# A change to a kernel

A Trainium2 kernel in raw Bass. Each change is traced through the code before it is run; then its result is given, and at the end why.

## The inputs

From the reference program:

~~~python
kernel_name = 'mk_metaformer_d2_conv_nchw256_7f2a2e'
~~~

The reference program's inputs, by name, type and shape:

~~~text
x: float32 [2, 256, 48, 48]
L0_conv_w_qkv: float32 [768, 256]
L0_conv_w_lepe: float32 [256, 1, 3, 3]
L0_conv_b_lepe: float32 [256]
L0_conv_w_proj: float32 [256, 256]
L0_conv_b_proj: float32 [256]
L0_ffn_Wr: float32 [256, 8]
L0_ffn_br: float32 [8]
L0_ffn_ln_g: float32 [8, 256]
L0_ffn_ln_b: float32 [8, 256]
L0_ffn_W1: float32 [8, 256, 1024]
L0_ffn_b1: float32 [8, 1024]
L0_ffn_W2: float32 [8, 1024, 256]
L0_ffn_b2: float32 [8, 256]
L1_conv_Wq: float32 [256, 256]
L1_conv_Wk: float32 [256, 256]
L1_conv_Wv: float32 [256, 256]
L1_conv_Wout: float32 [256, 768]
L1_conv_bout: float32 [256]
L1_ffn_router_w: float32 [8, 256]
L1_ffn_w1: float32 [8, 256, 256]
L1_ffn_b1: float32 [8, 256]
L1_ffn_w2: float32 [8, 256, 256]
L1_ffn_b2: float32 [8, 256]
~~~

## The kernel

This version passes the check below. Parts that the changes do not touch are left out, as marked.

~~~python
from contextlib import ExitStack
import concourse.bass as bass
from concourse import mybir
F32 = mybir.dt.float32
F16 = mybir.dt.float16
ALU = mybir.AluOpType
ACT = mybir.ActivationFunctionType
AX = mybir.AxisListType
ds = bass.ds
P = 128
B, C, HW = 2, 256, 48
N = HW * HW
T = B * N
CT = C // P
HEADS, HD = 8, 32
CH = 8 * HW
NCH = T // CH
QC = N // CH
KT = N // P
# ... lines 20 to 22 left out
SCALE = float(HD) ** -0.5
E = 8
WINDOWS = (48, 24, 12)
PADK = 3 * HD + 1
class Core:
    def __init__(self, nc, keep):
        self.nc, self.keep, self.n, self.phase = nc, keep, 0, []
    def sem(self, name):
        self.n += 1
        self.phase.append(self.nc.alloc_semaphore(name=f"{name}_{self.n}"))
        return self.phase[-1]
    def block(self):
        with self.nc.Block() as block:
            @block.sync
            def _(sp):
                for sem in self.phase:
                    sp.sem_inc(sem, 1)
# ... lines 40 to 46 left out
        for sem in self.phase:
            self.nc.release_semaphore(sem)
        self.phase.clear()
    def sb(self, ctx, name, shape, dt=F32):
        self.n += 1
        return ctx.enter_context(self.nc.sbuf_tensor(f"{name}_{self.n}", shape, dt))
    def ps(self, ctx, name, shape, dt=F32):
# ... lines 54 to 61 left out
def layer_norm(core, src, hi, lo, norm_const, eps_tile, whole=None, add_back=False):
    nc = core.nc
    mean_ones, var_rows, row_spread = norm_const
    with ExitStack() as ctx:
# ... lines 66 to 74 left out
        spreaded, norm_ready, hi_ready, lo_ready, back_ready = (
            core.sem(n) for n in ("spreaded", "norm_ready", "hi_ready", "lo_ready", "back_ready"))
# ... lines 77 to 80 left out
        def _(pe):
            def variance(c):
                pe.wait_ge(square_ready, c + 1 + 1)
                for k in range(CT):
                    mm = pe.matmul(var_ps[0:32, 0:CH], var_rows[:, c], square[:, c % 2, k, :],
                                   start=c == 0 and k == 0, stop=c == NCH - 1 and k == CT - 1)
                mm.then_inc(var_ready, 1)
            for c in range(NCH):
                if c >= 2:
                    pe.wait_ge(centred_ready, c - 1 + 1)
                for k in range(CT):
                    mm = pe.matmul(mean_ps[:, c % 2, 0:CH], mean_ones[:], src[:, k, chunk[c]],
                                   start=k == 0, stop=k == CT - 1)
                mm.then_inc(mean_ready, 1)
# ... lines 95 to 98 left out
            for c in range(NCH):
                if c >= 4:
                    pe.wait_ge(norm_ready, c - 3 + 1)
                pe.matmul(rstd_ps[:, c % 4, 0:CH], row_spread[:, c], rstd[:], start=True, stop=True).then_inc(spreaded, 1)
        @block.vector
        def _(dve):
# ... lines 105 to 115 left out
            for c in range(NCH):
                dve.wait_ge(spreaded, c + 1 + 1)
# ... lines 118 to 170 left out
def project(core, xh, xl, wqk, wv, qk_dram, v_dram, v_cm, sigmoid, k_tok=None):
# ... lines 172 to 174 left out
    with ExitStack() as ctx:
# ... lines 176 to 198 left out
        def _(pe):
            with pe.Fori(0, NCH) as c:
                chunk = ds(c * CH, CH)
                for m in range(4):
                    pe.wait_ge(lo_ready, 4 * c + 1)
                    for k in range(CT):
                        w = ds((m * CT + k) * P, P)
                        mm = split_matmul(pe, qk_ps[:, m, 0:CH], wqk_hi[:, w], wqk_lo[:, w],
                                          xh[:, k, chunk], xl[:, k, chunk], k == 0, k == CT - 1)
                    mm.then_inc(qk_made, 1)
                if v_cm is not None:
                    for m in range(CT):
                        pe.wait_ge(vcm_taken, 2 * c + 1)
                        for k in range(CT):
                            mm = split_matmul(pe, v_ps[:, m, 0:CH], wv_hi[:, k, m * P:(m + 1) * P],
                                              wv_lo[:, k, m * P:(m + 1) * P], xh[:, k, chunk], xl[:, k, chunk],
                                              k == 0, k == CT - 1)
                        mm.then_inc(vcm_made, 1)
                if k_tok is not None:
                    for t in range(SUB):
                        pe.wait_ge(kt_gated, 2 * c + 1)
                        out = v_ps[:, t // 2, (t % 2) * C:(t % 2 + 1) * C].rearrange("p (m c) -> p m c", m=CT)
                        tok = ds(c * CH + t * P, P)
                        for k in range(CT):
# ... lines 223 to 225 left out
                            mm = pe.matmul(out, xh[:, k, tok], half[1], start=False, stop=k == CT - 1)
                        mm.then_inc(kt_made, 1)
                for t in range(SUB):
                    pe.wait_ge(vt_taken, 2 * c + 1)
                    out = vt_ps[:, t // 2, (t % 2) * C:(t % 2 + 1) * C]
                    tok = ds(c * CH + t * P, P)
                    for k in range(CT):
                        pe.matmul(out, xh[:, k, tok], wv_hi[:, k, :], start=k == 0, stop=False)
                        pe.matmul(out, xl[:, k, tok], wv_hi[:, k, :], start=False, stop=False)
                        mm = pe.matmul(out, xh[:, k, tok], wv_lo[:, k, :], start=False, stop=k == CT - 1)
                    mm.then_inc(vt_made, 1)
        @block.scalar
        def _(act):
            with act.Fori(0, NCH // 2) as i:
                for b in range(2):
# ... lines 241 to 252 left out
                    if v_cm is not None:
                        for m in range(CT):
                            act.wait_ge(vcm_made, 2 * c + m + 2)
                            act.activation(v_cm[:, m, ds(c * CH, CH)], v_ps[:, m, 0:CH],
                                           ACT.Copy).then_inc(vcm_taken, 1)
                    if k_tok is not None:
# ... lines 259 to 264 left out
                        act.activation(k_tok[0][:, ds(c * SUB, SUB), :], k_gate[:, b], ACT.Copy).then_inc(kt_hi, 1)
# ... lines 266 to 269 left out
        def _(dve):
            with dve.Fori(0, NCH // 2) as i:
                for b in range(2):
# ... lines 273 to 282 left out
                    if sigmoid:
# ... lines 284 to 286 left out
                        dve.tensor_reduce(v_ss[:], v_sq[:].rearrange("p t (h d) -> p t h d", h=HEADS), AX.X,
# ... lines 288 to 294 left out
                        dve.tensor_tensor(heads, heads,
                                          v_inv[:].rearrange("p t h -> p (t h)").unsqueeze(2).broadcast_to([P, SUB * HEADS, HD]),
                                          ALU.mult).then_inc(v_ready, 1)
        @block.gpsimd
        def _(pool):
            if k_tok is not None:
                with pool.Fori(0, NCH // 2) as i:
                    for b in range(2):
                        c = 2 * i + b
                        pool.wait_ge(kt_hi, c + 2)
                        pool.tensor_tensor(k_tok[1][:, ds(c * SUB, SUB), :], k_gate[:, b],
                                           k_tok[0][:, ds(c * SUB, SUB), :], ALU.subtract).then_inc(kt_lo, 1)
        @block.sync
        def _(sp):
            with sp.Fori(0, NCH // 2) as i:
                for b in range(2):
                    c = 2 * i + b
                    chunk = ds(c * CH, CH)
# ... lines 313 to 319 left out
                        sp.wait_ge(vt_taken, 2 * c + 2 + 1)
                    sp.dma_start(v_dram[chunk, :].rearrange("(t p) c -> p t c", p=P), v_tok[:, b]).then_inc(v_stored[b], 16)
            for b in range(2):
                for s in (hi_stored[b], lo_stored[b], v_stored[b]):
# ... lines 324 to 333 stand in the diff
        qs = [core.sb(ctx, "qs", [PADK, 2, N], F16) for _ in range(2)]
# ... lines 335 to 345 stand in the diff
        tap_one = core.sb(ctx, "tap_one", [P, N])
        s_ps = [core.ps(ctx, "s_ps", [P, 2, 512]) for _ in range(2)]
        m_ps = core.ps(ctx, "m_ps", [P, 2, 512])
        acc_ps = core.ps(ctx, "acc_ps", [P, 512])
        t_ps = core.ps(ctx, "t_ps", [P, 512])
        names = ("const_in", "ones_set", "scored", "weighed", "valued", "acc_taken", "den_taken", "inverted", "spreaded",
                 "out_done", "row_ready", "turned", "neg_ready", "tap_step", "tap_added")
        (const_in, ones_set, scored, weighed, valued, acc_taken, den_taken, inverted, spreaded,
         out_done, row_ready, turned, neg_ready, tap_step, tap_added) = (core.sem(n) for n in names)
# ... lines 355 to 362 stand in the diff
        HEAD0, REST = 16 * 6, 16 * 7
        def upto(g, k, each, more):
            return g * (2 * each) + (k * each + more + 1)
        def halves(b):
            return (0, 64) if b == 0 else (64, 0)
        @block.sync
        def _(sp):
            def load(g, b):
                tok = ds(g % B * N, N)
                for h in range(2):
                    row = (g // B * 4 + 2 * b + h) * HD
                    for dst, first, order in ((qs[b], 0, (0, 0, 1)), (ks[b], C, (0, 1, 0))):
                        for part, half in enumerate(order):
                            sp.dma_start(dst[part * HD:(part + 1) * HD, h, :],
                                         qk_dram[half, ds(first + row, HD), tok]).then_inc((head0_in if h == 0 else rest_in)[b], 16)
                sp.dma_start(vs[b][:], v_dram[tok, ds((g // B * 4 + 2 * b) * HD, 2 * HD)].rearrange(
                    "(t p) c -> p t c", p=P)).then_inc(rest_in[b], 16)
            def place_max(g, b):
# ... lines 381 to 386 stand in the diff
            load(0, 1)
            place_max(0, 0)
            with sp.Fori(0, GROUPS - 1) as g:
                place_max(g, 1)
                sp.wait_ge(valued, (2 * g + 1) * UNITS + 1)
                load(g + 1, 0)
                place_max(g + 1, 0)
                sp.wait_ge(valued, (2 * g + 2) * UNITS + 1)
# ... lines 395 to 397 left out
        def _(pe):
            def scores(g, k, qc, b, kt):
                if not (isinstance(g, int) and g == k == qc == 0 and kt < 2):
                    pe.wait_ge(weighed, upto(g, k, UNITS, qc * KT + kt - 1))
                for h in range(2):
# ... lines 403 to 414 stand in the diff
                    if qc == 0:
                        pe.wait_ge(den_taken, upto(g, b, 1, 0))
                pe.wait_ge(weighed, upto(g, b, UNITS, qc * KT + kt + 1))
                num, low = halves(b)
# ... lines 419 to 424 stand in the diff
                mm.then_inc(valued, 1)
            def spread(g, k, b, qc):
# ... lines 427 to 433 stand in the diff
                pe.matmul(t_ps[0:2 * KT, 0:P], row_max[:].rearrange("p h t -> p (h t)"), ident[:],
                          start=True, stop=True).then_inc(turned, 1)
            def second_pass(g, b, first, last):
                for qc in range(QC):
                    before, h, tile, counts = max_schedule(qc)
                    step = 0
                    for kt in range(KT):
                        if kt < KT - 1:
                            scores(g, b, qc, b, kt + 1)
                        elif qc < QC - 1:
                            scores(g, b, qc + 1, b, 0)
# ... lines 445 to 460 stand in the diff
                        if kt == 9 and qc == QC - 1 and not last:
                            pe.wait_ge(out_done, upto(g, b, QC, 0) if not first else 1)
                            turn_max(g, b + 1)
            pe.wait_ge(const_in, 32 + 1)
# ... lines 465 to 479 stand in the diff
            second_pass(0, 0, True, False)
            second_pass(0, 1, False, False)
            with pe.Fori(1, GROUPS - 1) as g:
                second_pass(g, 0, False, False)
                second_pass(g, 1, False, False)
            second_pass(GROUPS - 1, 0, False, False)
            second_pass(GROUPS - 1, 1, False, True)
# ... lines 487 to 493 stand in the diff
                act.wait_ge(scored, chunk * KT + kt + 2)
                if not (isinstance(chunk, int) and chunk == 0 and kt < 3):
                    act.wait_ge(valued, chunk * KT + kt - 1)
                act.activation(prob[:, kt % 3], s_ps[kt % 2][:, :, 0:CH], ACT.Exp, scale=SCALE).then_inc(weighed, 1)
            def take(g, b, qc):
                num, low = halves(b)
                act.wait_ge(valued, ((2 * g + b) * QC + qc + 1) * KT + 1)
                act.activation(out_cm[num:num + 64, ds(g * N + qc * CH, CH)], acc_ps[num:num + 64, 0:CH],
                               ACT.Copy).then_inc(acc_taken, 1)
            def take_den(g, b):
                num, low = halves(b)
                act.wait_ge(inverted, 2 * g + b + 1)
                act.activation(den[low:low + 64, :], acc_ps[low:low + 64, 0:CH], ACT.Copy).then_inc(den_taken, 1)
            def pair_steps(g, b, last):
                chunk = (2 * g + b) * QC
                with act.Fori(0, QC - 1) as qc:
                    weigh(chunk + qc + 1, 0)
                    take(g, b, qc)
                    for kt in range(1, KT):
# ... lines 513 to 517 left out
                if not last:
                    for kt in range(1, KT):
                        weigh(chunk + QC, kt)
            for kt in range(KT):
# ... lines 522 to 526 left out
            pair_steps(GROUPS - 1, 1, True)
        @block.vector
        def _(dve):
            for b in range(2):
                dve.memset(ks[b][3 * HD:PADK, :, :], 1.0).then_inc(ones_set, 1)
# ... lines 532 to 544 stand in the diff
                dve.wait_ge(max_placed[1 - b], 32 * (g + b) + 1)
                dve.tensor_scalar(neg_max[:], t_ps[0:2 * KT, 0:P], -1.0, None, ALU.mult).then_inc(neg_ready, 1)
            def invert(g, b):
                num, low = halves(b)
                dve.wait_ge(den_taken, 2 * g + b + 2)
                dve.wait_ge(spreaded, (2 * g + b) * QC + 1)
                dve.reciprocal(rden[low:low + 64, :], den[low:low + 64, :]).then_inc(inverted, 1)
            def divide(g, b, qc):
                num, low = halves(b)
                dve.wait_ge(spreaded, upto(g, b, QC, qc + 1))
                dve.wait_ge(acc_taken, upto(g, b, QC, qc + 1))
                part = out_cm[num:num + 64, ds(g * N + qc * CH, CH)]
                dve.tensor_tensor(part, part, t_ps[num:num + 64, 0:CH], ALU.mult).then_inc(out_done, 1)
            def pair_steps(g, b, first, last):
                before_g = g - 1 + b
                if not first:
                    invert(before_g, 1 - b)
                for qc in range(QC):
                    before, h, tile, counts = max_schedule(qc)
# ... lines 564 to 570 stand in the diff
                if not last:
                    max_rows(g + b, 1 - b)
            banks = (m_ps, s_ps[0], s_ps[1])
# ... lines 574 to 580 stand in the diff
            with dve.Fori(1, GROUPS - 1) as g:
                pair_steps(g, 0, False, False)
                pair_steps(g, 1, False, False)
            pair_steps(GROUPS - 1, 0, False, False)
# ... lines 585 to 589 left out
        def _(pool):
            centre = [(0, 0)] + [(dy, dx) for dy in (-1, 0, 1) for dx in (-1, 0, 1) if (dy, dx) != (0, 0)]
            steps = 2 * len(centre)
            for g in range(GROUPS):
# ... lines 594 to 618 left out
                part = out_cm[:, g * N:(g + 1) * N]
                pool.tensor_tensor(part, part, tap_sum[:], ALU.add).then_inc(tap_added, 1)
# ... lines 621 to 636 left out
def window_steps(qc):
    parts = [window_parts(w) for w in WINDOWS]
    steps = []
    for kt in range(KT):
# ... lines 641 to 645 left out
def window_norms(core, qk_dram, k_tok, masks, mask_dram, head_sum_dram, rden):
# ... lines 647 to 650 left out
    W = len(WINDOWS)
    with ExitStack() as ctx:
# ... lines 653 to 664 left out
        def _(sp):
            sp.dma_start(masks[:], mask_dram).then_inc(const_in, 16)
            sp.dma_start(head_sum[:], head_sum_dram).then_inc(const_in, 16)
            with sp.Fori(0, NCH) as c:
                for m in range(CT):
                    sp.wait_ge(q_whole, CT * c + 1)
                    for half in range(2):
                        sp.dma_start(q_half[:, m, half], qk_dram[half, m * P:(m + 1) * P, ds(c * CH, CH)]).then_inc(q_in[m], 16)
        @block.tensor
        def _(pe):
# ... lines 675 to 680 left out
            for image in range(B):
                for qc in range(QC):
                    c = image * QC + qc
                    for m in range(CT):
                        for w in range(W):
                            pe.wait_ge(multiplied, CT * W * c + 1)
                            steps = [s for s in window_steps(qc) if w in s[2]]
                            for n, (kt, key, _) in enumerate(steps):
                                r0, r1 = parts[w][key] if n else (0, CH // HW)
                                cols = slice(r0 * HW, r1 * HW)
                                for half in range(2):
                                    mm = pe.matmul(box_ps[:, m * W + w, cols],
                                                   k_tok[half][:, image * KT + kt, m * P:(m + 1) * P],
                                                   masks[:, slots[w, key], cols], start=n == 0 and half == 0,
                                                   stop=n == len(steps) - 1 and half == 1)
                            mm.then_inc(boxed, 1)
# ... lines 697 to 701 left out
        def _(pool):
            pool.memset(rden[:], 0.0).then_inc(cleared, 1)
        @block.vector
        def _(dve):
            dve.wait_ge(cleared, 1 + 1)
            with dve.Fori(0, NCH) as c:
# ... lines 708 to 720 left out
                dve.reciprocal(rden[0:ROWS, ds(c * CH, CH)], den[:]).then_inc(inverted, 1)
POOL_COST = 1.9
def window_attention(core, qk_dram, v_dram, masks, o_dram):
    nc = core.nc
    W = len(WINDOWS)
    parts = [window_parts(w) for w in WINDOWS]
    slots = window_slots()
    plan = [(qc, *step) for qc in range(QC) for step in window_steps(qc)]
# ... lines 729 to 739 left out
    RING = 4
    mine = {who: [m for m in range(M) if on_pool[m] == who] for who in (False, True)}
    with ExitStack() as ctx:
        qs = [core.sb(ctx, "qs", [3 * HD, 2, N], F16) for _ in range(2)]
        ks = [core.sb(ctx, "ks", [3 * HD, 2, N], F16) for _ in range(2)]
        vs = [core.sb(ctx, "vs", [P, KT, 2 * HD]) for _ in range(2)]
# ... lines 746 to 756 left out
        def done_by(who, step):
            return sum(1 for m in mine[who] if items[m][0] <= step)
# ... lines 759 to 761 left out
        def _(sp):
            def load(g, b):
                tok = ds(g % B * N, N)
                for h in range(2):
                    row = (g // B * 4 + 2 * b + h) * HD
                    for dst, first, order in ((qs[b], 0, (0, 0, 1)), (ks[b], C, (0, 1, 0))):
                        for part, half in enumerate(order):
                            sp.dma_start(dst[part * HD:(part + 1) * HD, h, :],
                                         qk_dram[half, ds(first + row, HD), tok]).then_inc(loaded[b], 16)
                sp.dma_start(vs[b][:], v_dram[tok, ds((g // B * 4 + 2 * b) * HD, 2 * HD)].rearrange(
                    "(t p) c -> p t c", p=P)).then_inc(loaded[b], 16)
            def store(g, b):
                with sp.Fori(0, QC) as qc:
                    for w in range(W):
                        sp.wait_ge(taken, W * ((2 * g + b) * QC + qc) + w + 2)
                        sp.dma_start(o_dram[w, ds((g // B * 4 + 2 * b) * HD, 2 * HD), ds(g % B * N + qc * CH, CH)],
                                     result[lane(w):lane(w) + 2 * HD, w]).then_inc(stored[w], 16)
# ... lines 779 to 789 left out
        def _(pe):
            def scores(pair, n, b):
                qc, kt, _, _ = plan[n]
                pe.wait_ge(copied, pair * S + (n - 1 if n >= 2 else 0) + 1)
                for h in range(2):
                    mm = pe.matmul(s_ps[n % 2][:, h, 0:CH], ks[b][:, h, kt * P:(kt + 1) * P],
                                   qs[b][:, h, qc * CH:(qc + 1) * CH], start=True, stop=True)
                mm.then_inc(scored, 1)
            def values(pair, b):
                scores(pair, 0, b)
                scores(pair, 1, b)
                for m, (n, w) in enumerate(items):
# ... lines 802 to 809 left out
                    for h in range(2):
                        mm = pe.matmul(acc_ps[lane(w) + h * HD:lane(w) + (h + 1) * HD, w, cols],
                                       vs[b][:, kt, h * HD:(h + 1) * HD],
                                       kept[who][:, index % RING, h, cols], start=first_of[m], stop=last_of[m])
                    mm.then_inc(valued, 1)
# ... lines 815 to 819 left out
        def _(act):
            with act.Fori(0, PAIRS) as pair:
                def take(qc):
                    for w in range(W):
# ... lines 824 to 826 left out
                        lanes = slice(lane(w), lane(w) + 2 * HD)
# ... lines 828 to 836 left out
        def mask_items(engine, who, sem):
            with engine.Fori(0, PAIRS) as pair:
                for index, m in enumerate(mine[who]):
                    n, w = items[m]
                    engine.wait_ge(copied, pair * S + n + 2)
                    before = mine[who][index - RING] + 1 if index >= RING else 0
                    engine.wait_ge(valued, pair * M + before + 1)
# ... lines 844 to 854 left out
def project_out(core, x_cm, weight, bias, tiles, o_cm=None, o_dram=None, rden=None, spread=None, fetch=()):
    nc = core.nc
    scaled_too = o_dram is not None
    with ExitStack() as ctx:
# ... lines 859 to 861 left out
        made, added, spreaded, scaled, const_in = (
            core.sem(n) for n in ("made", "added", "spreaded", "scaled", "const_in"))
# ... lines 864 to 866 left out
        def _(sp):
            for dst, src in fetch:
                sp.dma_start(dst[:], src).then_inc(const_in, 16)
            if scaled_too:
                with sp.Fori(0, NCH // 2) as i:
                    for b in range(2):
                        sp.wait_ge(made, 4 * i + 1)
                        sp.dma_start(stage[:, b], o_dram[:, ds((2 * i + b) * CH, CH)].rearrange(
                            "(k p) t -> p k t", p=P)).then_inc(fetched[b], 16)
        @block.tensor
        def _(pe):
            if fetch:
                pe.wait_ge(const_in, 16 * len(fetch) + 1)
            with pe.Fori(0, NCH // 2) as i:
                for b in range(2):
                    chunk = ds((2 * i + b) * CH, CH)
                    if scaled_too:
                        for k in range(tiles):
                            pe.wait_ge(scaled, (2 * i + b) * tiles + k - 1) if b or k >= 3 else \
                                pe.wait_ge(scaled, 2 * i * tiles + 1)
                            pe.matmul(r_ps[:, k % 3, 0:CH], spread[:, k], rden[:, chunk],
                                      start=True, stop=True).then_inc(spreaded, 1)
                        pe.wait_ge(scaled, (2 * i + b + 1) * tiles + 1)
                    for m in range(CT):
                        pe.wait_ge(added, 4 * i + 1)
                        for k in range(tiles):
                            src = stage[:, b, k] if scaled_too else o_cm[:, k, chunk]
                            mm = pe.matmul(y_ps[:, 2 * b + m, 0:CH], weight[:, k, m * P:(m + 1) * P], src,
                                           start=k == 0, stop=k == tiles - 1)
                        mm.then_inc(made, 1)
        @block.vector
        def _(dve):
            with dve.Fori(0, NCH // 2) as i:
                for b in range(2):
                    if scaled_too:
                        dve.wait_ge(fetched[b], 16 * (i + 1) + 1)
                        for k in range(tiles):
                            dve.wait_ge(spreaded, (2 * i + b) * tiles + k + 2)
                            dve.tensor_tensor(stage[:, b, k], stage[:, b, k], r_ps[:, k % 3, 0:CH],
                                              ALU.mult).then_inc(scaled, 1)
                    for m in range(CT):
                        dve.wait_ge(made, 4 * i + 2 * b + m + 2)
                        x = x_cm[:, m, ds((2 * i + b) * CH, CH)]
                        dve.scalar_tensor_tensor(out=x, in0=y_ps[:, 2 * b + m, 0:CH], scalar=bias[:, m:m + 1], in1=x,
                                                 op0=ALU.add, op1=ALU.add).then_inc(added, 1)
def route(core, th, tl, wr, br, comb, iota):
    nc = core.nc
    wr_hi, wr_lo = wr
    with ExitStack() as ctx:
# ... lines 916 to 918 left out
        top, index, total, rest = (core.sb(ctx, n, small) for n in ("top", "index", "total", "rest"))
        l_ps = core.ps(ctx, "l_ps", [P, 512])
        made, step, exped = core.sem("made"), core.sem("step"), core.sem("exped")
# ... lines 922 to 925 left out
        def _(pe):
            with pe.Fori(0, TT) as t:
                out = l_ps[:, ds(t * E, E)]
                tok = ds(t * P, P)
                for k in range(CT):
                    pe.matmul(out, th[:, k, tok], wr_hi[:, k, :], start=k == 0, stop=False)
                    pe.matmul(out, tl[:, k, tok], wr_hi[:, k, :], start=False, stop=False)
                    mm = pe.matmul(out, th[:, k, tok], wr_lo[:, k, :], start=False, stop=k == CT - 1)
                mm.then_inc(made, 1)
        @block.scalar
        def _(act):
            act.wait_ge(step, 3 + 1)
            act.activation(prob[:], work[:], ACT.Exp).then_inc(exped, 1)
        @block.vector
        def _(dve):
            count = 0
            def then(ins):
                nonlocal count
                count += 1
                ins.then_inc(step, 1)
                dve.wait_ge(step, count + 1)
# ... lines 947 to 974 left out
def experts(core, x_cm, xh, xl, comb, w1, b1, w2, b2, hidden, ident, one, ln_g=None, ln_b=None):
    nc = core.nc
    MT = hidden // P
    HR = 4
# ... lines 979 to 981 left out
    with ExitStack() as outer:
        acc = core.sb(outer, "acc", [P, TT, C])
        with ExitStack() as ctx:
# ... lines 985 to 1043 left out
            def _(pe):
                if norm:
                    pe.wait_ge(small_in, 48 + 1)
                def bias_products(e):
                    pe.wait_ge(w_in, 32 * (e + 1) + 1)
                    pe.wait_ge(bias_ready, e + 1)
                    for m in range(MT):
                        for k in range(CT):
                            mm = pe.matmul(bias_ps[:, m:m + 1], w1_in[:, k, m * P:(m + 1) * P],
                                           b_all[:, ds(e, 1), k], start=k == 0, stop=k == CT - 1)
                    mm.then_inc(bias_made, 1)
                if norm:
                    bias_products(0)
                def hidden_products(b, e, j, s):
                    c = e * NCH + 2 * j + s
                    chunk = ds((2 * j + s) * CH, CH)
                    for m in range(MT):
                        pe.wait_ge(h_ready, 2 * MT * (e * (NCH // 2) + j) + 1) if s * MT + m < HR else \
                            pe.wait_ge(h_ready, c * MT + m + 2 - HR)
                        for k in range(CT):
                            mm = split_matmul(pe, h_ps[:, m % HR, 0:CH] if MT >= HR else h_ps[:, s * MT + m, 0:CH],
                                              w1s[b][0][:, k, m * P:(m + 1) * P], w1s[b][1][:, k, m * P:(m + 1) * P],
                                              xh[:, k, chunk], xl[:, k, chunk], k == 0, k == CT - 1)
                        mm.then_inc(h_made, 1)
                def output_products(b, e, j, s):
                    c = e * NCH + 2 * j + s
                    pe.wait_ge(h_split, (c + 1) * MT + 1)
                    for t in range(SUB):
                        pe.wait_ge(y_taken, c * SUB + 1)
                        tok = slice(t * P, (t + 1) * P)
                        for m in range(MT):
                            pe.matmul(y_ps[:, t, 0:C], hh[:, s, m, tok], w2s[b][0][:, m, :], start=m == 0, stop=False)
                            pe.matmul(y_ps[:, t, 0:C], hl[:, s, m, tok], w2s[b][0][:, m, :], start=False, stop=False)
                            mm = pe.matmul(y_ps[:, t, 0:C], hh[:, s, m, tok], w2s[b][1][:, m, :],
                                           start=False, stop=m == MT - 1)
                        mm.then_inc(y_made[s], 1)
# ... lines 1080 to 1103 left out
            def _(act):
                act.wait_ge(small_in, (48 if norm else 16) + 1)
                with act.Fori(0, E // 2) as i:
                    for b in range(2):
                        e = 2 * i + b
                        act.wait_ge(bias_ready, e + 2)
                        with act.Fori(0, NCH // 2) as j:
                            for s in range(2):
                                c = e * NCH + 2 * j + s
                                for m in range(MT):
# ... lines 1114 to 1116 left out
                                    bank = h_ps[:, m % HR, 0:CH] if MT >= HR else h_ps[:, s * MT + m, 0:CH]
                                    act.activation(h32[:, m % 2], bank, ACT.Gelu,
# ... lines 1119 to 1124 left out
            def _(dve):
# ... lines 1126 to 1128 left out
                def bias(e, half):
                    b1_one = b1_all[:, ds(e, 1), :].rearrange("p e m -> p (e m)")
# ... lines 1131 to 1141 left out
                def add_output(e, j, s):
                    for t in range(SUB):
                        dve.wait_ge(y_made[s], SUB * (e * (NCH // 2) + j) + t + 2)
                        tile = ds((2 * j + s) * SUB + t, 1)
                        weight = comb[:, tile, ds(e, 1)].rearrange("p t e -> p (t e)")
# ... lines 1147 to 1174 left out
def add_tokens(core, x_cm, acc, ident, comb, b2):
    nc = core.nc
    with ExitStack() as ctx:
# ... lines 1178 to 1181 left out
        t_ps = core.ps(ctx, "t_ps", [P, 2, CT, 512])
# ... lines 1183 to 1192 left out
        def _(act):
            with act.Fori(0, NCH // 2) as i:
                for b in range(2):
                    act.wait_ge(turned, 2 * i + 1)
                    act.activation(stage[:, b], acc[:, ds((2 * i + b) * SUB, SUB), :], ACT.Copy).then_inc(staged, 1)
# ... lines 1198 to 1206 left out
        def _(pe):
            pe.wait_ge(b2_in, 16 + 1)
            with pe.Fori(0, NCH // 2) as i:
                for b in range(2):
                    pe.wait_ge(weighed, 2 * i + b + 2)
                    pe.wait_ge(w_ready, 2 * i + 1)
                    for t in range(SUB):
                        mm = pe.transpose(w_ps[:, b, t * P:(t + 1) * P], weights[:, b, t], ident[:])
                    mm.then_inc(w_turned, 1)
                for b in range(2):
# ... lines 1217 to 1219 left out
                    for k in range(CT):
                        pe.matmul(t_ps[:, b, k, 0:CH], b2_rows[:, k * P:(k + 1) * P], turned_weights[:, b],
                                  start=True, stop=False)
                        for t in range(SUB):
                            mm = pe.matmul(t_ps[:, b, k, t * P:(t + 1) * P], stage[:, b, t, k * P:(k + 1) * P], ident[:],
                                           start=False, stop=t == SUB - 1)
                    mm.then_inc(turned, 1)
        @block.vector
        def _(dve):
            dve.wait_ge(cleared, 2 + 1)
            with dve.Fori(0, NCH // 2) as i:
                for b in range(2):
                    dve.wait_ge(w_turned, 2 * i + 1)
                    dve.tensor_copy(weights[:, b, :, 0:E], comb[:, ds((2 * i + b) * SUB, SUB), :]).then_inc(weighed, 1)
                for b in range(2):
                    dve.wait_ge(turned, 2 * i + b + 2)
                    x = x_cm[:, :, ds((2 * i + b) * CH, CH)]
                    dve.tensor_tensor(x, t_ps[:, b, :, 0:CH], x, ALU.add).then_inc(added, 1)
def metaformer(nc, ins, out):
    with ExitStack() as keep:
        core = Core(nc, keep)
# ... lines 1241 to 1245 left out
        ones32 = core.sb(keep, "ones32", [P, HD])
# ... lines 1247 to 1288 left out
        with ExitStack() as ctx:
# ... lines 1290 to 1303 left out
            softmax_attention(core, qk_dram, v_dram, v_cm, small["w_tap"], small["b_tap"], out_cm, ident,
                              ins["den_ones"], ins["den_spread"])
# ... lines 1306 to 1321 left out
        with ExitStack() as ctx:
            rden = core.sb(ctx, "rden", [P, T])
            with ExitStack() as windows:
                masks = core.sb(windows, "masks", [P, len(window_slots()), CH], F16)
                with ExitStack() as tokens:
# ... lines 1327 to 1335 left out
                    window_norms(core, qk_dram, k_tok, masks, ins["masks"], ins["head_sum"], rden)
# ... lines 1337 to 1341 left out
            project_out(core, x_cm, w_out, small["b_out"], 3 * CT, o_dram=o_dram.rearrange("w c t -> (w c) t"),
                        rden=rden, spread=spread, fetch=((w_out, ins["w_out"]), (spread, ins["head_spread"])))
# ... lines 1344 to 1362 left out
def window_masks(np):
    tiles = []
    for w in WINDOWS:
        for delta, sub in window_parts(w):
            key = sub * P + np.arange(P)
            query = np.arange(CH)
# ... lines 1369 to 1371 left out
            tiles.append(seen.astype(np.float16))
    return np.ascontiguousarray(np.stack(tiles, 1))
def kernel(**inputs):
    import numpy as np
    import concourse.bacc as bacc
    from concourse.bass_utils import run_bass_kernel_spmd as run
    a = {k: np.asarray(v) for k, v in inputs.items()}
    def tiled(w):
        return np.ascontiguousarray(w.reshape(-1, P, w.shape[1]).transpose(1, 0, 2))
    def by_channel(v):
        return np.ascontiguousarray(np.moveaxis(v.reshape(*v.shape[:-1], -1, P), -1, 0))
    def by_tile(q, k):
        both = np.concatenate([q, k], 1).reshape(CT, P, 4, P)
        return np.ascontiguousarray(both.transpose(1, 2, 0, 3).reshape(P, 4 * CT * P))
    head_sum = np.zeros((P, 3 * CT, 3 * HEADS), np.float32)
    for k in range(3 * CT):
        for p in range(P):
            head_sum[p, k, (k * P + p) // HD] = 1.0
    head_spread = np.zeros((P, 3 * CT, P), np.float32)
    head_spread[:3 * HEADS] = head_sum.transpose(2, 1, 0)
    var_rows, row_spread = np.zeros((P, NCH, 32), np.float32), np.zeros((32, NCH, P), np.float32)
    for c in range(NCH):
# ... lines 1394 to 1406 stand in the diff
        "x": a["x"].reshape(B, C, N),
        "w_qk0": by_tile(q0, k0), "w_v0": tiled(v0),
        "w_proj": tiled(a["L0_conv_w_proj"].T), "L0_conv_b_proj": by_channel(a["L0_conv_b_proj"]),
        "L0_conv_w_lepe": tiled(a["L0_conv_w_lepe"].reshape(C, 9)), "L0_conv_b_lepe": by_channel(a["L0_conv_b_lepe"]),
# ... lines 1411 to 1414 left out
        "var_rows": var_rows, "row_spread": row_spread, "den_ones": den_ones, "den_spread": den_spread,
        "masks": window_masks(np), "head_sum": head_sum, "head_spread": head_spread,
# ... lines 1417 to 1420 left out
    arrays = {k: np.ascontiguousarray(v) for k, v in arrays.items()}
    nc = bacc.Bacc("TRN2", target_bir_lowering=False, num_devices=1)
    ins = {k: nc.dram_tensor(f"in_{k}", v.shape, mybir.dt.from_np(v.dtype), kind="ExternalInput").ap()
# ... lines 1424 to 1428 left out
~~~

## The check

Each version is built for the chip and then run in the instruction-level simulator with its race detector on. The run must end, and the outputs must be finite and agree with the reference within bounds. A version can fail by a data race, a semaphore race, a deadlock, NaN or inf, wrong values, a read of memory that it has not written, or a refusal by the build. The simulator fills memory that was never written with NaN and refuses most reads of bytes that still belong to an earlier tile.

## Change 1, to the kernel above

~~~diff
--- before.py
+++ after.py
@@ -324,10 +324,10 @@
                     sp.wait_ge(s, 16 * (NCH // 2) + 1)
 def max_schedule(qc):
     if qc == 0:
-        return 0, 0, 0, [0] * 6 + [1] * 12
+        return 0, 0, 0, [0] * 6 + [2] * 12
     if qc == QC - 1:
-        return 96, 1, 14, [2, 1] * 4 + [0] * 10
-    return 12 + 21 * (qc - 1), (qc - 1) // 2, (4 + 7 * (qc - 1)) % KT, [2 if kt % 6 == 5 else 1 for kt in range(KT)]
+        return 24 + 42 * (QC - 2), 1, 14, [3] * 8 + [0] * 10
+    return 24 + 42 * (qc - 1), (qc - 1) // 2, (4 + 7 * (qc - 1)) % KT, [3 if kt % 3 == 2 else 2 for kt in range(KT)]
 def softmax_attention(core, qk_dram, v_dram, v_cm, w_tap, b_tap, out_cm, ident, den_ones_dram, den_spread_dram):
     nc = core.nc
     with ExitStack() as ctx:
@@ -335,11 +335,11 @@
         ks = [core.sb(ctx, "ks", [PADK, 2, N], F16) for _ in range(2)]
         vs = [core.sb(ctx, "vs", [P, KT, 2 * HD]) for _ in range(2)]
         prob = core.sb(ctx, "prob", [P, 3, 2, CH])
-        part_max = core.sb(ctx, "part_max", [P, 2, KT, 3])
+        part_max = core.sb(ctx, "part_max", [P, 2, KT, QC])
         row_max = core.sb(ctx, "row_max", [P, 2, KT])
         neg_max = core.sb(ctx, "neg_max", [2 * KT, P], F16)
         den_ones = core.sb(ctx, "den_ones", [P, QC, HD])
-        den_spread = core.sb(ctx, "den_spread", [P, 2, QC, P])
+        den_spread = core.sb(ctx, "den_spread", [P, QC, P])
         den = core.sb(ctx, "den", [P, CH])
         rden = core.sb(ctx, "rden", [P, CH])
         tap_sum = core.sb(ctx, "tap_sum", [P, N])
@@ -355,8 +355,9 @@
         head0_in = [core.sem("head0_in") for _ in range(2)]
         rest_in = [core.sem("rest_in") for _ in range(2)]
         max_placed = [core.sem("max_placed") for _ in range(2)]
-        m_scored = [core.sem("m_scored") for _ in range(2)]
-        m_taken = [core.sem("m_taken") for _ in range(2)]
+        m_scored = [[core.sem("m_scored") for _ in range(2)] for _ in range(2)]
+        m_taken = [[core.sem("m_taken") for _ in range(2)] for _ in range(2)]
+        first_scored, first_taken = core.sem("first_scored"), core.sem("first_taken")
         block = ctx.enter_context(core.block())
         UNITS = QC * KT
         GROUPS = PAIRS // 2
@@ -381,6 +382,8 @@
                 sp.wait_ge(neg_ready, 2 * g + b + 2)
                 for h in range(2):
                     sp.dma_start(qs[b][3 * HD:PADK, h, :], neg_max[h * KT:(h + 1) * KT, :]).then_inc(max_placed[b], 16)
+            for sem in (*m_scored[0], *m_taken[0]):
+                sp.sem_inc(sem, UNITS)
             load(0, 0)
             sp.dma_start(den_ones[:], den_ones_dram).then_inc(const_in, 16)
             sp.dma_start(den_spread[:], den_spread_dram).then_inc(const_in, 16)
@@ -403,12 +406,9 @@
                     mm = pe.matmul(s_ps[kt % 2][:, h, 0:CH], ks[b][:, h, kt * P:(kt + 1) * P],
                                    qs[b][:, h, qc * CH:(qc + 1) * CH], start=True, stop=True)
                 mm.then_inc(scored, 1)
-            def max_products(banks, b, h, tile, third):
-                for j in range(2):
-                    mm = pe.matmul(banks[:, j, 0:CH], qs[b][0:3 * HD, h, ds(tile * P, P)],
-                                   ks[b][0:3 * HD, h, (2 * third + j) * CH:(2 * third + j + 1) * CH],
-                                   start=True, stop=True)
-                mm.then_inc(m_scored[b], 1)
+            def max_products(bank, b, h, tile, part):
+                return pe.matmul(bank[:, 0:CH], qs[b][0:3 * HD, h, ds(tile * P, P)],
+                                 ks[b][0:3 * HD, h, part * CH:(part + 1) * CH], start=True, stop=True)
             def values(g, qc, b, kt):
                 if kt == 0:
                     pe.wait_ge(acc_taken, upto(g, b, QC, qc))
@@ -419,6 +419,8 @@
                 for h in range(2):
                     pe.matmul(acc_ps[num + h * HD:num + (h + 1) * HD, 0:CH], vs[b][:, kt, h * HD:(h + 1) * HD],
                               prob[:, kt % 3, h], start=kt == 0, stop=kt == KT - 1)
+            def weight_sums(qc, b, kt):
+                num, low = halves(b)
                 for h in range(2):
                     mm = pe.matmul(acc_ps[low + h * HD:low + (h + 1) * HD, 0:CH], den_ones[:, qc],
                                    prob[:, kt % 3, h], start=qc == 0 and kt == 0, stop=qc == QC - 1 and kt == KT - 1)
@@ -427,7 +429,7 @@
                 pe.wait_ge(inverted, upto(g, k, 1, 1))
                 pe.wait_ge(out_done, upto(g, k, QC, qc))
                 pe.wait_ge(neg_ready, upto(g, k, 1, 2))
-                pe.matmul(t_ps[:, 0:CH], den_spread[:, b, qc], rden[:], start=True, stop=True).then_inc(spreaded, 1)
+                pe.matmul(t_ps[:, 0:CH], den_spread[:, qc], rden[:], start=True, stop=True).then_inc(spreaded, 1)
             def turn_max(g, k):
                 pe.wait_ge(row_ready, upto(g, k, 1, 1))
                 pe.wait_ge(neg_ready, upto(g, k, 1, 0))
@@ -445,16 +447,20 @@
                         elif not last:
                             pe.wait_ge(max_placed[1 - b], 32 * g + (32 * (b + 1) + 1))
                             scores(g, b + 1, 0, 1 - b, 0)
-                        for turn in range(2):
+                        for turn in range(3):
                             if turn == 1:
                                 values(g, qc, b, kt)
+                            if turn == 2:
+                                weight_sums(qc, b, kt)
                             if not last and turn < counts[kt]:
                                 if step == 0 and qc == 0:
                                     pe.wait_ge(head0_in[1 - b], HEAD0 * (g + 1 + b) + 1)
                                 if step == 0 and qc == 3:
                                     pe.wait_ge(rest_in[1 - b], REST * (g + 1 + b) + 1)
-                                pe.wait_ge(m_taken[1 - b], g * UNITS + (b * UNITS + before + step + 1))
-                                max_products(m_ps, 1 - b, h, tile + step // 3, step % 3)
+                                j, count = step % 2, (before + step) // 2
+                                pe.wait_ge(m_taken[1 - b][j], g * UNITS + (b * UNITS + count + 1))
+                                max_products(m_ps[:, j], 1 - b, h, tile + step // QC, step % QC).then_inc(
+                                    m_scored[1 - b][j], 1)
                                 step += 1
                         if kt == (3 if qc == QC - 1 else 9) and not first:
                             spread(g, b - 1, 1 - b, qc)
@@ -465,15 +471,19 @@
             pe.wait_ge(ones_set, 4 + 1)
             pe.wait_ge(head0_in[0], HEAD0 + 1)
             banks = (m_ps, s_ps[0], s_ps[1])
+            def first_products(h, tile, third):
+                for j in range(2):
+                    mm = max_products(banks[third][:, j], 0, h, tile, 2 * third + j)
+                mm.then_inc(first_scored, 1)
             for third in range(3):
-                max_products(banks[third], 0, 0, 0, third)
+                first_products(0, 0, third)
             for h in range(2):
                 if h == 1:
                     pe.wait_ge(rest_in[0], REST + 1)
                 with pe.Fori(1 - h, KT) as tile:
                     for third in range(3):
-                        pe.wait_ge(m_taken[0], 3 * (h * KT + tile) + third - 1)
-                        max_products(banks[third], 0, h, tile, third)
+                        pe.wait_ge(first_taken, 3 * (h * KT + tile) + third - 1)
+                        first_products(h, tile, third)
             turn_max(0, 0)
             pe.wait_ge(max_placed[0], 32 + 1)
             scores(0, 0, 0, 0, 0)
@@ -487,7 +497,7 @@
             for qc in range(QC):
                 pe.wait_ge(inverted, PAIRS + 1)
                 pe.wait_ge(out_done, (PAIRS - 1) * QC + qc + 1)
-                pe.matmul(t_ps[:, 0:CH], den_spread[:, 1, qc], rden[:], start=True, stop=True).then_inc(spreaded, 1)
+                pe.matmul(t_ps[:, 0:CH], den_spread[:, qc], rden[:], start=True, stop=True).then_inc(spreaded, 1)
         @block.scalar
         def _(act):
             def weigh(chunk, kt):
@@ -532,13 +542,17 @@
             dve.memset(rden[:], 0.0).then_inc(ones_set, 1)
             dve.memset(den[:], 1.0).then_inc(ones_set, 1)
             dve.wait_ge(ones_set, 4 + 1)
-            def maximum(banks, b, count, h, tile, third):
-                dve.wait_ge(m_scored[b], count)
-                dve.tensor_reduce(part_max[:, h, ds(tile, 1), third:third + 1], banks[:, :, 0:CH], AX.XY,
-                                  ALU.max).then_inc(m_taken[b], 1)
+            def maximum(b, j, count, h, tile, part):
+                dve.wait_ge(m_scored[b][j], count)
+                dve.tensor_reduce(part_max[:, h, tile:tile + 1, part:part + 1], m_ps[:, j, 0:CH], AX.X,
+                                  ALU.max).then_inc(m_taken[b][j], 1)
             def max_rows(g, b):
                 pair = 2 * g + b
-                dve.wait_ge(m_taken[b], (g + 1) * UNITS + 1)
+                if isinstance(g, int) and g == b == 0:
+                    dve.wait_ge(first_taken, 3 * 2 * KT + 1)
+                else:
+                    for j in range(2):
+                        dve.wait_ge(m_taken[b][j], (g + 1) * UNITS + 1)
                 dve.wait_ge(turned, pair + 1)
                 dve.tensor_reduce(row_max[:], part_max[:], AX.X, ALU.max).then_inc(row_ready, 1)
                 dve.wait_ge(turned, pair + 2)
@@ -564,7 +578,7 @@
                     step = 0
                     for kt in range(KT):
                         for _ in range(0 if last else counts[kt]):
-                            maximum(m_ps, 1 - b, g * UNITS + (b * UNITS + before + step + 2), h, tile + step // 3, step % 3)
+                            maximum(1 - b, step % 2, g * UNITS + (b * UNITS + (before + step) // 2 + 2), h, tile + step // QC, step % QC)
                             step += 1
                         if kt == (3 if qc == QC - 1 else 9) and not first:
                             divide(before_g, 1 - b, qc)
@@ -574,7 +588,9 @@
             for h in range(2):
                 with dve.Fori(0, KT) as tile:
                     for third in range(3):
-                        maximum(banks[third], 0, 3 * (h * KT + tile) + third + 2, h, tile, third)
+                        dve.wait_ge(first_scored, 3 * (h * KT + tile) + third + 2)
+                        dve.tensor_reduce(part_max[:, h, ds(tile, 1), 2 * third:2 * third + 2].rearrange("p t j -> p (t j)"),
+                                          banks[third][:, :, 0:CH], AX.X, ALU.max).then_inc(first_taken, 1)
             max_rows(0, 0)
             pair_steps(0, 0, True, False)
             pair_steps(0, 1, False, False)
@@ -1394,13 +1410,13 @@
         var_rows[:, c, c] = 1.0 / C
         row_spread[c, c] = 1.0
     den_ones = np.zeros((P, QC, HD), np.float32)
-    den_spread = np.zeros((P, 2, QC, P), np.float32)
+    den_spread = np.zeros((P, QC, P), np.float32)
     for qc in range(QC):
         den_ones[:, qc, qc] = 1.0
         den_ones[:, :, QC:] = 1.0
         for b in range(2):
             for h in range(2):
-                den_spread[64 * (1 - b) + h * HD + qc, b, qc, 64 * b + h * HD:64 * b + (h + 1) * HD] = 1.0
+                den_spread[64 * (1 - b) + h * HD + qc, qc, 64 * b + h * HD:64 * b + (h + 1) * HD] = 1.0
     qkv = a["L0_conv_w_qkv"].reshape(HEADS, 3, HD, C)
     q0, k0, v0 = (qkv[:, i].reshape(C, C).T for i in range(3))
     arrays = {
~~~

### Trace

1. The diff, hunk by hunk.
 - `max_schedule`: twice as many steps (216 per pair), new `before` values.
 - `part_max` last axis becomes QC; `den_spread` loses its axis of 2.
 - `m_scored` and `m_taken` become [b][j]; `first_scored` and `first_taken` are added.
 - sync: `sp.sem_inc(sem, UNITS)` on `m_scored[0]` and `m_taken[0]`, four semaphores.
 - tensor: `max_products` is one matmul into one bank; `values` is split, `weight_sums` holds the denominator matmuls and the `valued` increment; `spread` uses `den_spread[:, qc]`.
 - second_pass: three turns, waits per bank j.
 - First pass: `first_products` on `first_*`; last spreads use the new shape.
 - vector: `maximum` reduces one bank; `max_rows` waits on both j; call sites are renumbered; the first pass writes two columns of `part_max`.
 - host: `den_spread` is rebuilt.

2. Constants: N=2304, CH=384, QC=6, KT=18, UNITS=108. The loads give heads `g // B * 4 + 2 * b`, so PAIRS=8 and GROUPS=4 fit.

3. Schedule. qc=0: 12 kt with 2 steps, 24 steps, tiles 0 to 3 of h=0. qc=1: before=24, tile 4, 6*3+12*2=42 steps, tiles 4 to 10. qc=2: before=66, tile 11, tiles 11 to 17. qc=3: before=108, h=1, tile 18%18=0, tiles 0 to 6. qc=4: before=150, tile 25%18=7, tiles 7 to 13. qc=5: before=192, tile 14, `[3] * 8` gives 24 steps, tiles 14 to 17. The total is 216 = 2*18*6, so every `part_max` element is written once per pair. Each `before` is even, so `j = step % 2` and `(before + step) // 2` number each bank's steps 0 to 107 without gaps.

4. Semaphore values for bank j, buffer 1. At g=0, b=0 the tensor engine waits `m_taken[1][j]` >= 0+count+1; the setup increment gives 1, so count 0 goes at once. DVE waits `m_scored[1][j]` >= count+2, reached by exactly count+1 products. Middle: count 54 needs 55 in `m_taken`, that is 54 reads of this bank. Last: count 107 needs 108. `max_rows(0, 1)` waits for 109 on both j. These agree.

5. Buffer 0 starts from the second half-group: g=0, b=1, count 0 waits `m_taken[0][j]` >= 109. The first pass no longer counts there; `sp.sem_inc(sem, UNITS)` supplies 108 on top of 1. The first DVE wait on `m_scored[0][j]` is 110 = 1+108+1. `max_rows(1, 0)` waits 217 = 1+108+108. At g=3 the last pair has `last` and issues none. Consistent.

6. Can the extra incrementer make a semaphore race? Sync increments both `m_scored[0]` before both `m_taken[0]`, and all four before `load(0, 0)`. The tensor engine waits `head0_in[0]`, met by DMAs issued after these increments, before any product. Its own increments of `m_scored[0]` therefore follow sync's. DVE increments `m_taken[0]` only after a score of that same tensor engine. No wait on these four has a value that either source could meet in exchange: 109 needs the full 108 from sync, and DVE cannot add before that wait passes. Ordered.

7. Is there a bank conflict on `m_ps`? It is [P,2,512] fp32, so each j is one 2 KiB bank, and CH=384 fits. The tensor engine writes bank j only after the previous read of bank j, while DVE may read bank 1-j. The Trainium skill (PSUM) says that collisions are per bank and quadrant, so different banks are safe.
 At the change of buffer, the first wait on the other semaphore set says nothing about the old set's last read. `turn_max` at kt==9 of qc=5 waits `row_ready`, which DVE gives after `max_rows` has waited for both `m_taken[..][j]` in full. All products end at kt=7, so this closes the crossing. The first pass is closed in the same way by `turn_max(0, 0)`.

8. First pass. Each `first_products` ends with one `first_scored` increment, 108 in all. For tile 0, third 0 to 2 fill `m_ps`, `s_ps[0]`, `s_ps[1]` without a wait. At tile=1, third=0, h=0 the wait is 3-1=2: one read, that of `m_ps`. The last is 3*35+2-1=106 = 1+105 reads, the bank pair's own previous read included. DVE waits 2, 3, 4 and so on, and `max_rows(0, 0)` waits 3*2*18+1=109. `scores` writes `s_ps` after `turn_max`. Closed.

9. Shapes of the reductions. First pass: in [P,2,384] over X gives [P,2]; the output is `[:, h, ds(tile, 1), 2t:2t+2]` merged to (t j). The t axis has size 1 with step 6, and j size 2 step 1. The merge needs size-1 axes to be ignored; `comb[:, tile, ds(e, 1)].rearrange("p t e -> p (t e)")` merges size-1 axes too, though with both sizes 1. `maximum`: in [P,384], out [P,1,1]: one element per partition on both sides, but with an extra size-1 axis. Whether the builder compares ranks is not shown; the element counts agree. This remains a small risk. Fp32 PSUM reads are legal for VectorE.

10. Split of `values`. The wait on `weighed` stays in `values`, before both halves. `mm.then_inc(valued, 1)` now belongs to `weight_sums`, where `mm` is defined. The skill (TensorE) says that matmuls complete in program order, so `valued` covers both halves, and prob slot kt%3 is not reused early. The products placed between go to `m_ps`, so the accumulation bits of `acc_ps` are untouched: numerator and denominator use different 32-partition quadrants in the same order as before. `acc_taken` and `den_taken` waits still precede both halves.

11. Can the products between them make a deadlock? A product waits on DVE's read two steps earlier. DVE may be held in `divide`, at kt 9 or 3, which needs `spread`, issued after the products of that same kt; DVE does all its reads for that kt first. `invert` waits `den_taken` of the finished pair; products at qc=0 start at kt=6, after `values` at kt=0 already waited for `den_taken`. `max_rows` comes after kt=7's products and the tensor engine meets it at kt=9. No cycle.

12. Do the products read loaded keys? At qc=0 step 0 `head0_in[1-b]` is waited for, and h=0 lasts through qc=2; h=1 begins at qc=3, where `rest_in` is waited for at step 0. Loads into buffer b follow `valued` of pair (g,b), during which products read buffer 1-b only. Closed.

13. `den_spread` merged. For b=0, rows 64+h*32+qc feed columns 0 to 63; for b=1, rows h*32+qc feed columns 64 to 127. A column has ones only in its own half's rows, so `t_ps[num:num+64]` is unchanged. The other half gets rden of another pair or the zero memset, finite, and is not read. `rden[:]` was read whole before, and `invert` waits for all earlier pairs' `spreaded`. DRAM and SBUF shapes are both [P,6,128].

14. `part_max` reuse: DVE's own reads in `max_rows` follow `m_taken` at the full count, which covers the completion that VectorE program order alone does not give. The next pair's writes follow `turned`, hence the finished row reduction. Closed. `isinstance(g, int) and g == b == 0` selects only the first call. SBUF: `part_max` grows 432 bytes per partition and `den_spread` shrinks 3072, so space falls.

15. Forecast: counts, banks and tiles all agree. The riskiest new access is the product into `m_ps[:, j]` after a change of buffer, closed by `row_ready` in `turn_max`. Left over are the rank of the `maximum` output and the detector's view of sync's 108, ordered by `head0_in`. A pass is expected.

Verdict before the run: it passes the check (chance of passing: 80 in 100).

### Result

The version passed the check.

## Why change 1 passed

A near version was refused by the build:

~~~text
AssertionError: ran out of SBUF while allocating tensor tap_one_116 (dt.float32[128, 2304]); need 9216B, have 8992B (base=220352, top=229344)
  line 1440, in kernel: metaformer(nc, ins, out)
  line 1318, in metaformer: softmax_attention(core, qk_dram, v_dram, v_cm, small["w_tap"], small["b_tap"], out_cm, ident,
  line 346, in softmax_attention: tap_one = core.sb(ctx, "tap_one", [P, N])
  line 52, in sb: return ctx.enter_context(self.nc.sbuf_tensor(f"{name}_{self.n}", shape, dt))
~~~

From that version to this one (the hunks that bear on the fault; 4 others are left out):

~~~diff
--- before.py
+++ after.py
@@ -340,5 +340,5 @@
         neg_max = core.sb(ctx, "neg_max", [2 * KT, P], F16)
         den_ones = core.sb(ctx, "den_ones", [P, QC, HD])
-        den_spread = core.sb(ctx, "den_spread", [P, 2, QC, P])
+        den_spread = core.sb(ctx, "den_spread", [P, QC, P])
         den = core.sb(ctx, "den", [P, CH])
         rden = core.sb(ctx, "rden", [P, CH])
@@ -428,5 +430,5 @@
                 pe.wait_ge(out_done, upto(g, k, QC, qc))
                 pe.wait_ge(neg_ready, upto(g, k, 1, 2))
-                pe.matmul(t_ps[:, 0:CH], den_spread[:, b, qc], rden[:], start=True, stop=True).then_inc(spreaded, 1)
+                pe.matmul(t_ps[:, 0:CH], den_spread[:, qc], rden[:], start=True, stop=True).then_inc(spreaded, 1)
             def turn_max(g, k):
                 pe.wait_ge(row_ready, upto(g, k, 1, 1))
@@ -496,5 +498,5 @@
                 pe.wait_ge(inverted, PAIRS + 1)
                 pe.wait_ge(out_done, (PAIRS - 1) * QC + qc + 1)
-                pe.matmul(t_ps[:, 0:CH], den_spread[:, 1, qc], rden[:], start=True, stop=True).then_inc(spreaded, 1)
+                pe.matmul(t_ps[:, 0:CH], den_spread[:, qc], rden[:], start=True, stop=True).then_inc(spreaded, 1)
         @block.scalar
         def _(act):
@@ -1409,5 +1411,5 @@
         row_spread[c, c] = 1.0
     den_ones = np.zeros((P, QC, HD), np.float32)
-    den_spread = np.zeros((P, 2, QC, P), np.float32)
+    den_spread = np.zeros((P, QC, P), np.float32)
     for qc in range(QC):
         den_ones[:, qc, qc] = 1.0
@@ -1415,5 +1417,5 @@
         for b in range(2):
             for h in range(2):
-                den_spread[64 * (1 - b) + h * HD + qc, b, qc, 64 * b + h * HD:64 * b + (h + 1) * HD] = 1.0
+                den_spread[64 * (1 - b) + h * HD + qc, qc, 64 * b + h * HD:64 * b + (h + 1) * HD] = 1.0
     qkv = a["L0_conv_w_qkv"].reshape(HEADS, 3, HD, C)
     q0, k0, v0 = (qkv[:, i].reshape(C, C).T for i in range(3))
~~~

The easiest place to break was SBUF space. `part_max` grows from `[P, 2, KT, 3]` to `[P, 2, KT, QC]`: 432 to 864 bytes per partition, 432 more. The line that pays for it is `den_spread = core.sb(ctx, "den_spread", [P, QC, P])`, 3072 bytes instead of 6144.

The near version kept `[P, 2, QC, P]`. Its message says `tap_one` needs 9216B and has 8992B, so 224 are missing. By plain byte sums, the old kernel had 208 to spare there and this version has 2848. The rule, that the build refuses a tensor that does not fit, comes from the message.

The merge keeps values right because the two halves use separate rows: `64 * (1 - b) + h * HD + qc` feeds only columns from `64 * b`. A column of `t_ps[num:num + 64]` thus sees its own pair's `rden` rows. The other rows carry zero weights and finite values, and `den_spread[:, qc]` needs no `b`.

The near version's semaphore numbering also differs, but it stopped at the allocation, so that was not run. Those hunks are among the 4 left out, so its counts cannot be checked here. Here `sp.sem_inc(sem, UNITS)` supplies 108, which the waits with `b * UNITS` and `(g + 1) * UNITS + 1` expect.

On a chip. No chip run of this version is shown, and a pass in the simulator leaves that open.

The trace in hindsight. Step 14 closed the real risk with the right numbers, 432 bytes added and 3072 removed, a net fall of 2640. It did not show how tight the limit was: the growth alone exceeds the 208 bytes spare. Step 13 showed why the smaller `den_spread` keeps its values.

Step 15 named the products at the change of buffer as the riskiest access, whereas the near failure was space.

The pass settles both doubts of step 15: the builder accepted the output of `maximum`, and the detector accepted sync's 108. It also accepts the merge of size-1 axes in step 9, which was partly a guess. Step 2's PAIRS=8 rested on a left-out line.

To carry over. When a change enlarges one SBUF tensor in a nearly full kernel, add up its growth in bytes against what the same change frees, and check that a merged constant still gives each output column only its own rows.
